# A change to a kernel

A Trainium2 kernel in raw Bass. Each change is traced through the code before it is run; then its result is given, and at the end why.

## The reference

~~~python
import numpy as np
import jax
import jax.numpy as jnp
def _softmax(x, axis=-1):
    return jax.nn.softmax(x, axis=axis)
def _gelu(x):
    return jax.nn.gelu(x, approximate=True)
def _silu(x):
    return jax.nn.silu(x)
def _sigmoid(x):
    return jax.nn.sigmoid(x)
def _layernorm(x, axis=-1, eps=1e-05):
    m = jnp.mean(x, axis=axis, keepdims=True)
    v = jnp.var(x, axis=axis, keepdims=True)
    return (x - m) / jnp.sqrt(v + eps)
def _scatter_add(tgt, idx, src, axis=0):
    return tgt.at[idx].add(src)
def _segment_sum(src, seg, n):
    return jax.ops.segment_sum(src, seg, n)
kernel_name = 'mk_prb_d1_jaxref_r8_658770'
def setup_inputs(seed: int=0):
    np.random.seed(seed)
    _w = jnp.asarray
    def _L0_attn_setup():
        import jax, jax.numpy as jnp
        import numpy as np
        import itertools
        B, T, C, H = (2, 256, 128, 8)
        HD = C // H
        def _head_dirs():
            signs = [-1.0, 1.0]
            tri = np.array(list(itertools.product(signs, repeat=3)), dtype=np.float32)
            tri = tri / np.linalg.norm(tri, axis=1, keepdims=True)
            return jnp.asarray(tri[:H])
        key = jax.random.key(seed)
        ks = jax.random.split(key, 5)
        w = lambda k, sh: jax.random.normal(k, sh, dtype=jnp.float32) * 0.02
        return {'x': jax.random.normal(ks[0], (B, T, C), dtype=jnp.float32), 'Wq': w(ks[1], (H * 3, C)), 'Wk': w(ks[2], (H * 3, C)), 'Wv': w(ks[3], (C, C)), 'Wo': w(ks[4], (C, C)), 'scale': jnp.asarray(1.0 / np.sqrt(3.0), dtype=jnp.float32)}
    _L0_attn_in = _L0_attn_setup()
    def _L0_ffn_setup():
        import jax, jax.numpy as jnp
        import numpy as np
        def _bitlinear(x, w_latent):
            scale = jax.lax.stop_gradient(jnp.clip(jnp.mean(jnp.abs(w_latent), axis=1, keepdims=True), 1e-05, None))
            tern = jnp.clip(jnp.round(w_latent / scale), -1.0, 1.0)
            w = w_latent + jax.lax.stop_gradient(tern - w_latent)
            return x @ (w * scale).T
        key = jax.random.key(seed)
        ks = jax.random.split(key, 6)
        dim, hidden, rank = (128, 512, 16)
        B, S = (4, 512)
        x = jax.random.normal(ks[0], (B, S, dim), dtype=jnp.float32)
        w_fc = 0.02 * jax.random.normal(ks[1], (hidden, dim), dtype=jnp.float32)
        w_proj = 0.02 * jax.random.normal(ks[2], (dim, hidden), dtype=jnp.float32)
        u = 0.02 * jax.random.normal(ks[3], (hidden, rank), dtype=jnp.float32)
        v = 0.02 * jax.random.normal(ks[4], (rank, dim), dtype=jnp.float32)
        fast_b = jax.random.normal(ks[5], (rank, rank), dtype=jnp.float32)
        gate = jnp.float32(0.05)
        return {'x': x, 'fast_b': fast_b, 'w_fc': w_fc, 'w_proj': w_proj, 'u': u, 'v': v, 'gate': gate}
    _L0_ffn_in = _L0_ffn_setup()
    _d = {'L0_attn_x': _L0_attn_in['x'], 'L0_attn_Wq': _L0_attn_in['Wq'], 'L0_attn_Wk': _L0_attn_in['Wk'], 'L0_attn_Wv': _L0_attn_in['Wv'], 'L0_attn_Wo': _L0_attn_in['Wo'], 'L0_attn_scale': _L0_attn_in['scale'], 'L0_ffn_fast_b': _L0_ffn_in['fast_b'], 'L0_ffn_w_fc': _L0_ffn_in['w_fc'], 'L0_ffn_w_proj': _L0_ffn_in['w_proj'], 'L0_ffn_u': _L0_ffn_in['u'], 'L0_ffn_v': _L0_ffn_in['v'], 'L0_ffn_gate': _L0_ffn_in['gate']}
    _x0 = _d['L0_attn_x']
    _d['L0_attn_x'] = jax.random.normal(jax.random.fold_in(jax.random.key(seed), 1), (2, 1024, 128), dtype=_x0.dtype)
    del _x0
    return _d
def reference(L0_attn_x, L0_attn_Wq, L0_attn_Wk, L0_attn_Wv, L0_attn_Wo, L0_attn_scale, L0_ffn_fast_b, L0_ffn_w_fc, L0_ffn_w_proj, L0_ffn_u, L0_ffn_v, L0_ffn_gate):
    def _L0_attn_ref(x, Wq, Wk, Wv, Wo, scale):
        import jax, jax.numpy as jnp
        import numpy as np
        import itertools
        B, T, C, H = (2, 256, 128, 8)
        HD = C // H
        def _head_dirs():
            signs = [-1.0, 1.0]
            tri = np.array(list(itertools.product(signs, repeat=3)), dtype=np.float32)
            tri = tri / np.linalg.norm(tri, axis=1, keepdims=True)
            return jnp.asarray(tri[:H])
        Bb, Tt, Cc = x.shape
        dirs = _head_dirs()
        q3 = (x @ Wq.T).reshape(Bb, Tt, H, 3).transpose(0, 2, 1, 3)
        k3 = (x @ Wk.T).reshape(Bb, Tt, H, 3).transpose(0, 2, 1, 3)
        v = (x @ Wv.T).reshape(Bb, Tt, H, HD).transpose(0, 2, 1, 3)
        q_on_dir = jnp.einsum('bhtd,hd->bht', q3, dirs)
        k_on_dir = jnp.einsum('bhtd,hd->bht', k3, dirs)
        scores = jnp.einsum('bhtd,bhsd->bhts', q3, k3) * scale + q_on_dir[..., :, None] * k_on_dir[..., None, :]
        causal = jnp.tril(jnp.ones((Tt, Tt), dtype=bool))
        scores = jnp.where(causal, scores, -jnp.inf)
        attn = jax.nn.softmax(scores, axis=-1)
        out = jnp.einsum('bhts,bhsd->bhtd', attn, v)
        out = out.transpose(0, 2, 1, 3).reshape(Bb, Tt, Cc)
        return out @ Wo.T
    def _L0_ffn_ref(x, fast_b, w_fc, w_proj, u, v, gate):
        import jax, jax.numpy as jnp
        import numpy as np
        def _bitlinear(x, w_latent):
            scale = jax.lax.stop_gradient(jnp.clip(jnp.mean(jnp.abs(w_latent), axis=1, keepdims=True), 1e-05, None))
            tern = jnp.clip(jnp.round(w_latent / scale), -1.0, 1.0)
            w = w_latent + jax.lax.stop_gradient(tern - w_latent)
            return x @ (w * scale).T
        h = _bitlinear(x, w_fc) + gate * (x @ v.T @ fast_b.T @ u.T)
        r = jnp.maximum(h, 0.0)
        return _bitlinear(r * r, w_proj)
    x = L0_attn_x
    xn = _layernorm(x, axis=-1)
    x = x + _L0_attn_ref(xn, L0_attn_Wq, L0_attn_Wk, L0_attn_Wv, L0_attn_Wo, L0_attn_scale) + _L0_ffn_ref(xn, L0_ffn_fast_b, L0_ffn_w_fc, L0_ffn_w_proj, L0_ffn_u, L0_ffn_v, L0_ffn_gate)
    return x
_drawn_inputs = setup_inputs
def setup_inputs(seed=0):
    import zlib
    import numpy as np
    out = dict(_drawn_inputs(seed))
    spreads = {}
    factors = {'L0_attn_Wq': 8.0,
     'L0_attn_Wk': 8.0,
     'L0_attn_Wv': 8.0,
     'L0_attn_Wo': 8.0,
     'L0_ffn_fast_b': 8.0,
     'L0_ffn_w_fc': 4.266,
     'L0_ffn_w_proj': 3.242,
     'L0_ffn_u': 8.0,
     'L0_ffn_v': 8.0}
    for name, (base, spread) in spreads.items():
        noise = np.random.default_rng([zlib.crc32(name.encode()), seed]).standard_normal(out[name].shape)
        drawn = base * np.exp(spread * noise) if base else spread * noise
        out[name] = jnp.asarray(drawn.astype(out[name].dtype))
    for name, factor in factors.items():
        out[name] = (out[name] * factor).astype(out[name].dtype)
    return out
~~~

## The kernel

This version passes the check below. Parts that the changes do not touch are left out, as marked.

~~~python
import concourse.bass as bass
from concourse import mybir
from contextlib import ExitStack
import numpy as np
B, T, C, H = 2, 1024, 128, 8
HD = C // H
HID, RANK = 512, 16
P = 128
NT = B * T // P
TPB = T // P
HG = 4
G = H // HG
CH = 512
NCH = T // CH
TPC = CH // P
NC = B * G * NCH
HC = HID // P
FP = HC // 2
NPART = 3
NQ = 3 * H
MROW = 3 * NPART * NPART
NEG = -1.0e30
LN_EPS = 1e-05
MIN_SCALE = 1e-05
PSLOTS = 5
TICK, WARM = 3.41, 1.275
VB, AB = 3, 2
CID, CMASK = 0, P
CDIR = 2 * P
CONE = CDIR + NQ
C16 = CONE + 2
HID16, HMASK16, HSEL16 = 0, P, 2 * P
HEND = HSEL16 + 8 * P
CEND = C16 + HEND // 2
def constants():
    k = np.zeros((P, CEND), np.float32)
    k[:, CID:CID + P] = np.eye(P)
    k[:, CMASK:CMASK + P] = np.where(np.arange(P)[None, :] > np.arange(P)[:, None], NEG, 0.0)
    sel = np.zeros((P, 8 * P), np.float32)
    for g in range(G):
        for j in range(HG):
            for i in range(NPART):
                for n in range(NPART):
                    for d in range(3):
                        col = 32 * j + 3 * (NPART * i + n) + d
                        comp = 3 * (HG * g + j) + d
                        for side, part, row in ((0, i, comp), (1, n, NQ + comp)):
                            low = part == 2
                            at = ((2 * side + low) * G + g) * P + col
                            sel[row + (64 if low else 64 * part), at] = 1.0
    signs = np.array([[-1.0 if not (h >> (2 - d)) & 1 else 1.0 for d in range(3)] for h in range(H)], np.float32)
    dirs = signs / np.linalg.norm(signs, axis=1, keepdims=True)
    for h in range(H):
        k[3 * h:3 * h + 3, CDIR + 3 * h:CDIR + 3 * h + 3] = np.outer(dirs[h], dirs[h])
    for j in range(HG):
        k[32 * j + MROW:32 * j + MROW + NPART, CONE] = 1.0
    halves = np.concatenate([k[:, CID:CID + P], k[:, CMASK:CMASK + P], sel], axis=1)
    k[:, C16:] = np.ascontiguousarray((halves.view(np.uint32) >> 16).astype(np.uint16)).view(np.float32)
    return k
CHUNKS = [(0, 0, 0), (0, 1, 0), (0, 0, 1), (0, 1, 1), (1, 0, 1), (1, 1, 1), (1, 0, 0), (1, 1, 0)]
def coords(c):
    return CHUNKS[c]
def quarter(b, chunk):
    return b * NCH + chunk
def closing(q):
    return max(c for c in range(NC) if quarter(coords(c)[0], coords(c)[2]) == q)
def max_units(c):
    chunk = coords(c)[2]
    first = TPC * chunk
    groups = [(0, [(first + n, 0, CH)]) for n in range(TPC)] if chunk else []
    groups += [(chunk, [(first, 0, P), (first + 1, P, 2 * P)])]
    groups += [(chunk, [(first + n, 0, (n + 1) * P)]) for n in range(2, TPC)]
    return [(half, pair, tiles) for half, tiles in groups for pair in range(HG // 2)]
def steps(c):
    chunk = coords(c)[2]
    out = []
    for j in range(TPC * (chunk + 1)):
        first = max(0, P * (j - TPC * chunk))
        out.append((j, first, CH - first))
    return out
def diagonal(c, step):
    return steps(c)[step][0] >= TPC * coords(c)[2]
STEP0 = [sum(len(steps(k)) for k in range(c)) for c in range(NC + 1)]
QUARTERS = B * NCH
LAST = quarter(coords(NC - 1)[0], coords(NC - 1)[2])
LAST_ST = ("st", NC - 1, len(steps(NC - 1)) - 1, 1)
STEPS = [(c, n) for c in range(NC) for n in range(len(steps(c)))]
CLOSED = sorted(range(QUARTERS), key=closing)
def spec(item):
    kind, c = item[0], item[1]
    behind = [(kind, c - 1)] if kind in ("var", "std", "xn", "xT", "qk", "mid", "low", "v") and c else []
    if kind == "x":
        return 0, None, "dma", (3.3, 6.0, 10.5, 11.0)[c], []
    if kind == "fc":
        return 0, None, "dma", (5.5, 8.0)[c], []
    if kind == "mix":
        return 0, None, "dve", 0.2, [("fc", 0)]
    if kind == "weights":
        return {"wqk": (0.4, "v", "dve", 0.15, [("mix", 0)]), "wvo": (0.3, "v", "dve", 0.4, []),
                "lora_u": (0.3, "v", "dve", 0.6, []), "lora_b": (0.9, "v", "dve", 0.65, [("weights", "lora_u")]),
                "w1": (1.8, "v", "dve", 0.6, [("weights", "lora_b"), ("ternary", 0)]),
                "w2": (0.45, "v", "dve", 0.6, [("ternary", 1)])}[c]
    if kind == "ternary":
        return 0, None, "pool", 5.2, [("signs", c)]
    if kind == "signs":
        return 0, None, "dve", (2.5, 2.0)[c], [("fc", c)]
    if kind == "var":
        return 0, None, "dve", 1.5, [("x", c)] + behind
    if kind == "std":
        return 0, None, "act", 0.25, [("var", c if c == 0 else QUARTERS - 1)] + behind
    if kind == "rstd":
        return 0, None, "dve", 1.0, [("std", c)]
    if kind == "xn":
        return (0, None, "dve", 1.1, [("rstd", 0)]) if c == 0 else (0, None, "pool", 1.4, [("rstd", 1)] + behind)
    if kind == "xT":
        return 0.43, "a", "act", 0.5, [("xn", c)] + behind
    if kind == "qk":
        return 0.86, "v", "dve", 1.2, [("xT", c), ("weights", "wqk")] + behind + \
            ([("mid", c - 2), ("low", c - 2)] if c >= 2 else [])
    if kind == "mid":
        return 0, None, "act", 0.53, [("qk", c)] + behind
    if kind == "low":
        return (0, None, "dve", 0.65, [("mid", c)] + behind) if c == 0 else (0, None, "pool", 1.3, [("mid", c)] + behind)
    if kind == "sel":
        return 0.86, "a", "act", 1.1, [("low", c)]
    if kind == "v":
        return 0.86, "a", "act", 0.5, [("xT", c), ("weights", "wvo")] + behind
    if kind == "ffn":
        return 1.72, "a", "act", 0.93, [("weights", "w1"), ("xT", c // FP)]
    if kind == "square":
        return 0, None, "pool", 1.95, [("ffn", c)]
    if kind == "y0":
        return 0.88, "a" if item[2] == 0 else None, None, 0, \
            [("weights", "w2"), LAST_ST] + [("square", c * FP + j) for j in range(FP)]
    if kind == "y":
        if c == LAST:
            return 0.45, None, "dve", 0.35, [("oB", c)] + [("y0", c, n) for n in range(TPC)]
        return 2.2, "v", "dve", 0.35, [("oB", c), ("weights", "w2")] + [("square", c * FP + j) for j in range(FP)]
    if kind == "oB":
        return 0.43, "v", "dve", 0.6, [("oT", closing(c))]
    b, g, chunk = coords(c)
    if kind == "max":
        half, pair, tiles = max_units(c)[item[2]]
        deps = [("sel", quarter(b, k), g) for k in range(chunk + 1)] + ([("prep", c - 2)] if c >= 2 else [])
        keys = sum(k for _, _, k in tiles)
        return keys / 2400 + 0.003, "v", "dve", (0.115 if half == chunk else 0.08) * len(tiles) + keys / 960, deps
    if kind == "top":
        return 0, None, "dve", 0.15, [("max", c, len(max_units(c)) - 1)]
    if kind == "prep":
        return 0, None, "pool", 1.3, [("top", c)] + ([("maxT", c - 2)] if c >= 2 else [])
    if kind == "maxT":
        return 0.22, "v", "dve", 0.6, [("prep", c)]
    if kind == "st":
        step, pair = item[2:]
        n, cols = STEP0[c] + step, steps(c)[step][2]
        deps = [("maxT", c)]
        if n >= PSLOTS:
            deps.append(("pv",) + STEPS[n - PSLOTS])
        return cols / 2400 + 0.003, "a", "act", \
            0.075 + 2 * cols / 1200 + (1.3 if item[1:] == (0, 0, 0) else 0), deps
    if kind == "pv":
        deps = [("st", c, item[2], 1)] + [("v", quarter(b, k)) for k in range(chunk + 1)]
        if item[2] == 0 and c >= 1:
            deps.append(("ocopy", c - 1))
        return 4 * steps(c)[item[2]][2] / 2400 + 0.02, None, None, 0, deps
    if kind == "ocopy":
        return 0, None, "act", 0.5, [("pv", c, len(steps(c)) - 1)] + ([("oT", c - 2)] if c >= 2 else [])
    assert kind == "oT"
    return 0.43, "v", "dve", 0.65, [("ocopy", c)]
IDLE = {("weights", "wqk"): 12, ("xT", 0): 7, ("qk", 0): 2, ("sel", 0, 0): 6}
SWITCH, ISSUE = 0.09, 0.05
PASSED = {"maxima": 0.75, "scores": 0.8, "values": -3.9, "first": -0.5, "second": -0.3, "norms": 0.25, "tokens": 0.5, "later": 0.5,
          "hidden": 0.7, "project": 1.05, "maxima_T": 0.9, "sums": 0.8, "outs": 0.65}
LEADS = {"maxima": 0.18, "later": 0.95, "hidden": 0.89}
def schedule():
    maxima, scores, sums, outs = [], [], [], []
    for c in range(NC):
        maxima += [("max", c, u) for u in range(len(max_units(c)))] + [("top", c), ("prep", c)]
        for n in range(len(steps(c))):
            scores += [("st", c, n, 0), ("st", c, n, 1)]
        sums += [("pv", c, n) for n in range(len(steps(c)))] + [("ocopy", c)]
        outs.append(("oT", c))
        q = quarter(coords(c)[0], coords(c)[2])
        if c == closing(q):
            outs += [("oB", q)] + [("y", q, half) for half in range(2)]
    begun = [("y0", LAST, n) for n in range(TPC)]
    sums = sums[:-2] + [begun[0]] + sums[-2:] + [begun[1], outs[-4], begun[2], outs[-3], begun[3]] + outs[-2:]
    outs = outs[:-4]
    def prologue(q):
        return [("xT", q), ("qk", q), ("mid", q), ("low", q)] + [("sel", q, g) for g in range(G)] + [("v", q)]
    opening = [("x", q) for q in range(QUARTERS)] + [("fc", 0), ("fc", 1)] \
        + [("var", 0), ("std", 0), ("rstd", 0), ("xn", 0), ("mix", 0), ("weights", "wqk"), ("xT", 0), ("signs", 0),
           ("qk", 0), ("mid", 0), ("low", 0), ("ternary", 0), ("sel", 0, 0)]
    norms = [("var", q) for q in range(1, QUARTERS)] + [("std", 1), ("rstd", 1)]
    tokens = [("xn", q) for q in range(1, QUARTERS)]
    early = [prologue(0)[5:], prologue(1)]
    late_tokens = [x for q in range(NCH, QUARTERS) for x in prologue(q)]
    hidden = [("weights", "lora_u"), ("weights", "lora_b"), ("weights", "w1")]
    project = [("signs", 1), ("ternary", 1), ("weights", "w2")]
    for f in range(QUARTERS * FP):
        hidden += [("ffn", f), ("square", f)]
    order, done = [], {}
    tick = [0.0, 0.0, False]
    array = {"mode": "full", "next": 1.3, "ends": [1.3] * HG}
    clock = {"dve": 0.0, "act": 0.0, "pool": 0.0}
    banks = {"v": [0.0] * VB, "a": [0.0] * AB}
    count = {"v": 0, "a": 0}
    def slots(item):
        return 2 if item[0] == "max" else 1
    def begins(item):
        kind = item[0]
        mode = {"max": "row", "st": "row", "pv": "column"}.get(kind, "full")
        pair = max_units(item[1])[item[2]][1] if kind == "max" else item[3] if kind == "st" else None
        groups = list(range(HG)) if pair is None else [2 * pair, 2 * pair + 1]
        at = max([array["next"]] + [array["ends"][h] for h in groups])
        if mode != array["mode"]:
            at = max(array["ends"]) + SWITCH
        return at, mode, groups
    def start(item):
        pe, ring, reader, cost, deps = spec(item)
        if any(d not in done for d in deps):
            return None
        at = max([0.0] + [done[d] for d in deps])
        if pe:
            at = max(at, begins(item)[0])
            if ring:
                for n in range(slots(item)):
                    at = max(at, banks[ring][(count[ring] + n) % len(banks[ring])])
        elif reader != "dma":
            at = max(at, clock[reader])
        return at
    def run(at, work):
        while work > 1e-9:
            while at >= tick[0] + TICK:
                tick[:] = tick[0] + TICK, 0.0, tick[1] >= WARM
            slow = 1 if tick[2] else 2
            part = min(work, (tick[0] + TICK - at) / slow)
            tick[1] += part
            at += part * slow
            work -= part
        return at
    def place(item):
        pe, ring, reader, cost, deps = spec(item)
        if item in IDLE:
            array["next"] = run(max(array["ends"]), IDLE[item] * 0.2135)
            array["ends"] = [array["next"]] * HG
        at = start(item)
        order.append(item)
        if pe:
            _, array["mode"], groups = begins(item)
            end = run(at, pe)
            array["next"] = at + ISSUE * len(groups)
            if item[0] == "st" and diagonal(*item[1:3]):
                end = run(end + SWITCH, 2 * P / 2400 + 0.006)
                array["mode"], array["next"], groups = "full", end, range(HG)
            for h in groups:
                array["ends"][h] = end
            at = end + 0.2
        for _ in range(slots(item)):
            if reader and reader != "dma":
                at = clock[reader] = max(clock[reader], at) + cost
            elif reader:
                at += cost
            if ring:
                banks[ring][count[ring] % len(banks[ring])] = at + 0.1
                count[ring] += 1
        done[item] = at + 0.1
    streams = {"maxima": maxima, "scores": scores, "values": [("weights", "wvo")], "first": early[0],
               "second": early[1], "norms": norms, "later": late_tokens, "tokens": tokens, "hidden": hidden,
               "project": project, "maxima_T": [("maxT", c) for c in range(NC)], "sums": sums, "outs": outs}
    for item in opening:
        place(item)
    works = {name: sum(spec(x)[0] + spec(x)[3] for x in stream) for name, stream in streams.items()}
    left = dict(works)
    def late(name):
        ahead = left["scores"] / works["scores"] - left[name] / works[name]
        return PASSED[name] + (20.0 if name in LEADS and ahead > LEADS[name] else 0.0)
    while any(streams.values()):
        best = None
        for name, stream in streams.items():
            if stream and (at := start(stream[0])) is not None:
                at += late(name)
                if best is None or at < best[0]:
                    best = (at, name)
        assert best is not None, streams
        item = streams[best[1]].pop(0)
        left[best[1]] -= spec(item)[0] + spec(item)[3]
        place(item)
    return order
ORDER = schedule()
VEC_UNITS = [y for x in ORDER if spec(x)[1] == "v" for y in ([x + (0,), x + (1,)] if x[0] == "max" else [x])]
ACT_UNITS = [x for x in ORDER if spec(x)[1] == "a"]
VEC_AT = {x: n for n, x in enumerate(VEC_UNITS)}
ACT_AT = {x: n for n, x in enumerate(ACT_UNITS)}
SEL_AT = {x: n for n, x in enumerate(x for x in ORDER if x[0] == "sel")}
def build(nc, x, Wq, Wk, Wv, Wo, scale, fast_b, w_fc, w_proj, u, v, gate, consts, out):
    f32, bf16 = mybir.dt.float32, mybir.dt.bfloat16
    ALU, ACT, AX = mybir.AluOpType, mybir.ActivationFunctionType, mybir.AxisListType
    ctx = ExitStack()
    with ctx:
        def sb(name, shape, dt=f32):
            return ctx.enter_context(nc.sbuf_tensor(name, shape, dt))
        def ps(name, shape):
            return ctx.enter_context(nc.psum_tensor(name, shape, f32))
        def sem(name):
            return ctx.enter_context(nc.semaphore(name))
        x_sb = sb("x_sb", [P, NT, C])
        xn = sb("xn", [P, NT, C])
        xnT = sb("xnT", [P, B * T])
# ... lines 310 to 333 left out
        V = sb("V", [P, NT, H, 32])
# ... lines 335 to 337 left out
        M16 = sb("M16", [P, 2, TPC, HG, 32], bf16)
        oT = sb("oT", [P, 2, CH])
        inv = sb("inv", [P, 2, TPC, HG])
        on, onT = sb("on", [P, QUARTERS, TPC, G, HG, HD]), sb("onT", [P, QUARTERS, CH])
# ... lines 342 to 346 left out
        ld_x = [sem(f"ld_x{i}") for i in range(4)]
        ld_id, ld_k, ld_16, ld_mask, ld_qk, ld_vo, ld_fc, ld_pj, ld_lora = (
            sem(n) for n in ("ld_id", "ld_k", "ld_16", "ld_mask", "ld_qk", "ld_vo", "ld_fc", "ld_pj", "ld_lora"))
        v_full, v_free, a_full, a_free = (sem(n) for n in ("v_full", "v_free", "a_full", "a_free"))
        o_copied = sem("o_copied")
# ... lines 352 to 363 left out
        def _(sp):
            xv = x.rearrange("b (n p) c -> p (b n) c", p=P)
            ov = out.rearrange("b (n p) c -> p (b n) c", p=P)
            def load_tokens(q):
                sp.dma_start(x_sb[:, TPC * q:TPC * (q + 1), :], xv[:, TPC * q:TPC * (q + 1), :]).then_inc(ld_x[q], 16)
            load_tokens(0)
            sp.dma_start(k_sb[:, CID:CID + P], consts[:, CID:CID + P]).then_inc(ld_id, 16)
            sp.dma_start(k_sb[:, CDIR:C16], consts[:, CDIR:C16]).then_inc(ld_k, 16)
            sp.dma_start(k_sb[:, C16:CEND], consts[:, C16:CEND]).then_inc(ld_16, 16)
# ... lines 373 to 396 left out
            def link(ins):
                chain[0] += 1
                ins.then_inc(pool_chain, 1)
                pool.wait_ge(pool_chain, chain[0])
# ... lines 401 to 452 left out
        def _(dve):
            chain = [0]
            def link(ins):
                chain[0] += 1
                ins.then_inc(dve_chain, 1)
                dve.wait_ge(dve_chain, chain[0])
            def filled(unit):
                dve.wait_ge(v_full, VEC_AT[unit] + 1)
                return vbank[VEC_AT[unit] % VB]
            for item in ORDER:
# ... lines 463 to 474 left out
                elif kind == "mix":
                    dve.wait_ge(ld_qk, 48)
                    dve.wait_ge(ld_id, 16)
                    dve.wait_ge(ld_k, 16)
                    nc.vector.scalar_tensor_tensor(out=mix[:, :], in0=k_sb[0:NQ, CID:CID + NQ],
# ... lines 480 to 579 left out
                                                             op0=ALU.mult, op1=ALU.min)
                    else:
                        ins = nc.vector.tensor_scalar(nmax[:, c % 2, :, :], pm[:, c % 2, 0, :, :], -1.0, None, ALU.mult)
                    ins.then_inc(maxima_ready, 1)
                elif kind == "maxT":
                    b, g, chunk = coords(item[1])
                    q = Qr[:, g, b * T + chunk * CH:b * T + (chunk + 1) * CH]
                    src = filled(item)
                    nc.vector.tensor_tensor(q, src[:, :], q, ALU.add).then_inc(v_free, 1)
                elif kind == "oT":
                    c = item[1]
                    b, g, chunk = coords(c)
                    o = filled(item)[:, :].rearrange("p (n h r) -> p n h r", n=TPC, h=HG)
                    link(nc.vector.reciprocal(inv[:, c % 2, :, :], o[:, :, :, HD]))
                    nc.vector.tensor_tensor(on[:, quarter(b, chunk), :, g, :, :], o[:, :, :, 0:HD],
                                            inv[:, c % 2, :, :, None].to_broadcast([P, TPC, HG, HD]),
                                            ALU.mult).then_inc(v_free, 1)
                elif kind == "oB":
                    src = filled(item)
                    nc.vector.tensor_copy(onT[:, item[1], :], src[:, :]).then_inc(v_free, 1)
                elif kind == "y":
                    _, q, half = item
                    t0, n = q * TPC + half * TPC // 2, TPC // 2
                    if q != LAST:
                        src, done = filled(item)[:, 0:n * P], v_free
                    else:
                        dve.wait_ge(last_full, half + 1)
                        src, done = abank[ACT_AT[("y0", LAST, 0)] % AB][:, half, 0:n * P], last_summed
                    nc.vector.tensor_tensor(y_sb[:, t0:t0 + n, :], src.rearrange("p (n c) -> p n c", n=n),
                                            x_sb[:, t0:t0 + n, :], ALU.add).then_inc(done, 1)
        @block.scalar
        def _(act):
            def filled(unit):
                act.wait_ge(a_full, ACT_AT[unit] + 1)
                return abank[ACT_AT[unit] % AB]
            act.dma_start(Wq_sb[:, :], Wq).then_inc(ld_qk, 16)
            act.dma_start(Wk_sb[:, :], Wk).then_inc(ld_qk, 16)
            act.dma_start(scale_c[:, :], scale.to_broadcast([NQ, 1])).then_inc(ld_qk, 16)
            for item in ORDER:
                kind = item[0]
                if kind == "std":
                    s = slice(0, TPC) if item[1] == 0 else slice(TPC, NT)
                    act.wait_ge(var_ready, 1 if item[1] == 0 else QUARTERS)
                    nc.scalar.activation(std[:, s], var[:, s], ACT.Sqrt).then_inc(std_ready, 1)
                elif kind == "xT":
                    src = filled(item)
                    nc.scalar.copy(xnT[:, item[1] * CH:(item[1] + 1) * CH], src[:, 0, :]).then_inc(a_free, 1)
                elif kind == "qk":
                    q = item[1]
                    act.wait_ge(v_full, VEC_AT[item] + 1)
                    if q == 0:
                        act.wait_ge(parts_zero, 1)
                    nc.scalar.copy(part_hm[0:2 * NQ, q * CH:(q + 1) * CH],
                                   vbank[VEC_AT[item] % VB][0:2 * NQ, :]).then_inc(hi_ready, 1)
                elif kind == "mid":
                    q = item[1]
                    cols = slice(q * CH, (q + 1) * CH)
                    act.wait_ge(v_free, VEC_AT[("qk", q)] + 1)
                    nc.scalar.copy(part_hm[64:64 + 2 * NQ, cols], res[64:64 + 2 * NQ, q % 2, :]).then_inc(mid_ready, 1)
                elif kind == "sel":
                    _, q, g = item
                    cols = slice(q * CH, (q + 1) * CH)
                    act.wait_ge(keys_full, SEL_AT[item] + 1)
                    keys = abank[ACT_AT[item] % AB][:, 1, :]
                    nc.scalar.activation(Kr[:, g, cols], keys, ACT.Identity,
                                         bias=k_sb[:, CONE:CONE + 1]).then_inc(k_rows, 1)
                    nc.scalar.copy(Qr[:, g, cols], filled(item)[:, 0, :]).then_inc(a_free, 1)
                elif kind == "v":
                    q = item[1]
                    src = filled(item)
                    if q == 0:
                        act.wait_ge(ones_ready, 1)
                    nc.scalar.copy(V[:, q * TPC:(q + 1) * TPC, :, 0:HD],
                                   src[:, 0, :].rearrange("p (n h d) -> p n h d", h=H, d=HD)).then_inc(a_free, 1)
                elif kind == "ffn":
                    q, j = item[1] // FP, 2 * (item[1] % FP)
                    src = filled(item)
                    nc.scalar.activation(r2[:, j:j + 2, q * CH:(q + 1) * CH], src[:, :, :],
                                         ACT.Relu).then_inc(a_free, 1)
                elif kind == "st":
                    _, c, step, pair = item
                    n = STEP0[c] + step
                    cols = steps(c)[step][2]
                    if n >= PSLOTS and pair == 0:
                        act.wait_ge(pv_done, n - PSLOTS + 1)
                    src = filled(item)
                    nc.scalar.activation(Pr[:, n % PSLOTS, 2 * pair:2 * pair + 2, 0:cols], src[:, :, 0:cols],
                                         ACT.Exp).then_inc(a_free, 1)
                elif kind == "ocopy":
                    c = item[1]
                    act.wait_ge(pv_done, STEP0[c + 1])
                    if c >= 2:
                        act.wait_ge(v_full, VEC_AT[("oT", c - 2)] + 1)
                    nc.scalar.copy(oT[:, c % 2, :], obank[:, :]).then_inc(o_copied, 1)
        @block.tensor
        def _(pe):
            def empty(unit):
                if unit in VEC_AT:
                    n = VEC_AT[unit]
                    if n >= VB:
                        pe.wait_ge(v_free, n - VB + 1)
                    return vbank[n % VB]
                n = ACT_AT[unit]
                if n >= AB:
                    pe.wait_ge(a_free, n - AB + 1)
                return abank[n % AB]
            def vec_read(unit):
                pe.wait_ge(v_free, VEC_AT[unit] + 1)
            def act_read(unit):
                pe.wait_ge(a_free, ACT_AT[unit] + 1)
            def hidden_part(o, q, n, first):
                t = (q * TPC + n) * P
                at = n % 2 * P
                for j in range(HC):
                    nc.tensor.matmul(o[:, at:at + P], r2[:, j, t:t + P], w2T[:, j, :],
                                     start=j == 0 and first, stop=False)
            def keep_clock(n):
                zeros = mask_row[:, 0:CH // 2].bitcast(bf16)
                for _ in range(n):
                    nc.tensor.matmul(obank[:, :], zeros[:, 0:P], zeros, start=True, stop=True)
            pe.wait_ge(mask_zero, 1)
            for item in ORDER:
                kind = item[0]
                if item in IDLE:
                    keep_clock(IDLE[item])
                if kind == "weights":
                    o = empty(item)
                    if item[1] == "wqk":
                        pe.wait_ge(ld_id, 16)
                        pe.wait_ge(ld_qk, 48)
                        pe.wait_ge(mix_ready, 1)
                        nc.tensor.matmul(o[:, 0:NQ], Wq_sb[:, :], mix[:, :], start=True, stop=True)
                        last = nc.tensor.matmul(o[:, NQ:2 * NQ], Wk_sb[:, :], k_sb[0:NQ, CID:CID + NQ],
                                                start=True, stop=True)
                    elif item[1] == "wvo":
                        pe.wait_ge(ld_vo, 32)
                        nc.tensor.transpose(o[:, 0:P], Wv_sb[:, :], ident)
                        last = nc.tensor.transpose(o[:, P:2 * P], Wo_sb[:, :], ident)
                    elif item[1] == "lora_u":
                        pe.wait_ge(ld_lora, 64)
                        for j in range(HC):
                            last = nc.tensor.transpose(o[0:RANK, j * P:(j + 1) * P], u_sb[:, j, :], ident)
                    elif item[1] == "lora_b":
                        vec_read(("weights", "lora_u"))
                        last = nc.tensor.matmul(o[0:RANK, :], fb_sb[:, :], uT[:, :], start=True, stop=True)
                    elif item[1] == "w1":
                        pe.wait_ge(w1_ready, 1)
                        vec_read(("weights", "lora_b"))
                        for j in range(HC):
                            nc.tensor.matmul(o[:, j * P:(j + 1) * P], wfc_sb[:, j, :], ident, start=True, stop=False)
                            last = nc.tensor.matmul(o[:, j * P:(j + 1) * P], v_sb[:, :], loraB[:, j * P:(j + 1) * P],
                                                    start=False, stop=True)
                    else:
                        pe.wait_ge(w2_ready, 1)
                        for j in range(HC):
                            last = nc.tensor.transpose(o[:, j * P:(j + 1) * P], wpj_sb[:, j * P:(j + 1) * P], ident)
                    last.then_inc(v_full, 1)
                elif kind == "xT":
                    q = item[1]
                    o = empty(item)
                    pe.wait_ge(xn_ready, q + 1)
                    if q == 0:
                        pe.wait_ge(ld_id, 16)
                    for n in range(TPC):
                        last = nc.tensor.transpose(o[:, 0, n * P:(n + 1) * P], xn[:, q * TPC + n, :], ident)
                    last.then_inc(a_full, 1)
                elif kind == "qk":
                    q = item[1]
                    o = empty(item)
                    act_read(("xT", q))
                    vec_read(("weights", "wqk"))
                    nc.tensor.matmul(o[0:2 * NQ, :], wqkT[:, :], xnT[:, q * CH:(q + 1) * CH], start=True,
                                     stop=True).then_inc(v_full, 1)
                elif kind == "sel":
                    _, q, g = item
                    cols = slice(q * CH, (q + 1) * CH)
                    o = empty(item)
                    pe.wait_ge(ld_16, 16)
                    pe.wait_ge(mid_ready, q + 1)
                    pe.wait_ge(lo_ready, q + 1)
                    for side in (1, 0):
                        nc.tensor.matmul(o[:, side, :], sel16[:, 2 * side * G + g, :], part_hm[:, cols],
                                         start=True, stop=False)
                        last = nc.tensor.matmul(o[:, side, :], sel16[:, (2 * side + 1) * G + g, :],
                                                part_lo[:, cols], start=False, stop=True)
                        last.then_inc(keys_full if side else a_full, 1)
                elif kind == "v":
                    q = item[1]
                    o = empty(item)
                    act_read(("xT", q))
                    vec_read(("weights", "wvo"))
                    for n in range(TPC):
                        t = slice((q * TPC + n) * P, (q * TPC + n + 1) * P)
                        last = nc.tensor.matmul(o[:, 0, n * P:(n + 1) * P], xnT[:, t], wvoT[:, 0, :],
                                                start=True, stop=True)
                    last.then_inc(a_full, 1)
                elif kind == "ffn":
                    q, j = item[1] // FP, 2 * (item[1] % FP)
                    o = empty(item)
                    vec_read(("weights", "w1"))
                    act_read(("xT", q))
                    for k in range(2):
                        last = nc.tensor.matmul(o[:, k, :], w1T[:, (j + k) * P:(j + k + 1) * P],
                                                xnT[:, q * CH:(q + 1) * CH], start=True, stop=True)
                    last.then_inc(a_full, 1)
                elif kind == "max":
                    c = item[1]
                    b, g, chunk = coords(c)
                    half, pair, tiles = max_units(c)[item[2]]
                    if item[2] == 0:
                        act_read(("sel", quarter(b, chunk), g))
                        pe.wait_ge(k_rows, SEL_AT[("sel", quarter(b, chunk), g)] + 1)
                    o = [empty(item + (n,)) for n in range(2)]
                    k0 = b * T + half * CH
                    for i, at, keys in tiles:
                        q0 = b * T + i * P
                        for n in range(2):
                            r = slice(32 * (2 * pair + n), 32 * (2 * pair + n) + 32)
                            last = nc.tensor.matmul(o[n][:, at:at + keys], Qr[r, g, q0:q0 + P], Kr[r, g, k0:k0 + keys],
                                                    start=True, stop=True)
                            if i == tiles[-1][0]:
                                last.then_inc(v_full, 1)
                elif kind == "maxT":
                    c = item[1]
                    o = empty(item)
                    pe.wait_ge(prep_ready, c + 1)
                    for n in range(TPC):
                        last = nc.tensor.matmul(o[:, n * P:(n + 1) * P],
                                                M16[:, c % 2, n, :, :].rearrange("p j r -> p (j r)"), ident16[:, :],
                                                start=True, stop=True)
                    last.then_inc(v_full, 1)
                elif kind == "st":
                    _, c, step, pair = item
                    b, g, chunk = coords(c)
                    j, first, cols = steps(c)[step]
                    o = empty(item)
                    if step == 0 and pair == 0:
                        vec_read(("maxT", c))
                    q0 = b * T + chunk * CH + first
                    k0 = b * T + j * P
                    for n in range(2):
                        h = 2 * pair + n
                        r = slice(32 * h, 32 * h + 32)
                        last = nc.tensor.matmul(o[:, n, 0:cols], Kr[r, g, k0:k0 + P], Qr[r, g, q0:q0 + cols],
                                                start=True, stop=not diagonal(c, step))
                    if diagonal(c, step):
                        for n in range(2):
                            last = nc.tensor.matmul(o[:, n, 0:P], mask16[:, :], ident16[:, :], start=False, stop=True)
                    last.then_inc(a_full, 1)
                elif kind == "pv":
                    _, c, step = item
                    b, g, chunk = coords(c)
                    j, first, cols = steps(c)[step]
                    n = STEP0[c] + step
                    if step == 0:
                        act_read(("v", quarter(b, chunk)))
                        if c:
                            pe.wait_ge(o_copied, c)
                    act_read(("st", c, step, 1))
                    for h in range(HG):
                        last = nc.tensor.matmul(obank[32 * h:32 * h + 32, first:CH],
                                                V[:, b * TPB + j, HG * g + h, :], Pr[:, n % PSLOTS, h, 0:cols],
                                                start=step == 0, stop=step == len(steps(c)) - 1)
                    last.then_inc(pv_done, 1)
                elif kind == "oT":
                    c = item[1]
                    o = empty(item)
                    pe.wait_ge(o_copied, c + 1)
                    for n in range(TPC):
                        last = nc.tensor.transpose(o[:, n * P:(n + 1) * P], oT[:, c % 2, n * P:(n + 1) * P], ident)
                    last.then_inc(v_full, 1)
                elif kind == "oB":
                    q = item[1]
                    o = empty(item)
                    vec_read(("oT", closing(q)))
                    for n in range(TPC):
                        last = nc.tensor.transpose(o[:, n * P:(n + 1) * P],
                                                   on[:, q, n, :, :, :].rearrange("p g h d -> p (g h d)"), ident)
                    last.then_inc(v_full, 1)
                elif kind == "y0":
                    _, q, n = item
                    if n == 0:
                        last_pair = empty(item)
                        vec_read(("weights", "w2"))
                        pe.wait_ge(r2_ready, (q + 1) * FP)
                    hidden_part(last_pair[:, n // 2, :], q, n, first=n % 2 == 0)
                elif kind == "y":
                    _, q, half = item
                    o = last_pair[:, half, :] if q == LAST else empty(item)
                    vec_read(("oB", q))
                    vec_read(("weights", "w2"))
                    pe.wait_ge(r2_ready, (q + 1) * FP)
                    for n in range(2 * half, 2 * half + 2):
                        if q != LAST:
                            hidden_part(o, q, n, first=True)
                        at = n % 2 * P
                        last = nc.tensor.matmul(o[:, at:at + P], onT[:, q, n * P:(n + 1) * P],
                                                wvoT[:, 1, :], start=False, stop=q != LAST or n % 2 == 1)
                    last.then_inc(last_full if q == LAST else v_full, 1)
_INS = ["L0_attn_x", "L0_attn_Wq", "L0_attn_Wk", "L0_attn_Wv", "L0_attn_Wo", "L0_attn_scale", "L0_ffn_fast_b",
        "L0_ffn_w_fc", "L0_ffn_w_proj", "L0_ffn_u", "L0_ffn_v", "L0_ffn_gate"]
def kernel(**inputs):
# ... lines 882 to 887 left out
    for name in _INS:
# ... lines 889 to 892 left out
        args.append(nc.dram_tensor(f"in_{name}", a.shape, _mybir.dt.from_np(a.dtype), kind="ExternalInput").ap())
    k = constants()
    arrays["in_consts"] = k
    args.append(nc.dram_tensor("in_consts", k.shape, _mybir.dt.float32, kind="ExternalInput").ap())
    args.append(nc.dram_tensor("out_y", (B, T, C), _mybir.dt.float32, kind="ExternalOutput").ap())
# ... lines 898 to 901 left out
~~~

## The check

Each version is built for the chip and then run in the instruction-level simulator with its race detector on. The run must end, and the outputs must be finite and agree with the reference within bounds. A version can fail by a data race, a semaphore race, a deadlock, NaN or inf, wrong values, a read of memory that it has not written, or a refusal by the build. The simulator fills memory that was never written with NaN and refuses most reads of bytes that still belong to an earlier tile.

## Change 1, to the kernel above

~~~diff
--- before.py
+++ after.py
@@ -169,9 +169,9 @@
     return 0.43, "v", "dve", 0.65, [("ocopy", c)]
 IDLE = {("weights", "wqk"): 12, ("xT", 0): 7, ("qk", 0): 2, ("sel", 0, 0): 6}
 SWITCH, ISSUE = 0.09, 0.05
-PASSED = {"maxima": 0.75, "scores": 0.8, "values": -3.9, "first": -0.5, "second": -0.3, "norms": 0.25, "tokens": 0.5, "later": 0.5,
-          "hidden": 0.7, "project": 1.05, "maxima_T": 0.9, "sums": 0.8, "outs": 0.65}
-LEADS = {"maxima": 0.18, "later": 0.95, "hidden": 0.89}
+PASSED = {'maxima': 0.66, 'scores': 0.8, 'values': -13.11, 'first': 1.35, 'second': 0.76, 'norms': -0.39, 'tokens': -8.52, 'later': 0.87, 'hidden': 1.25,
+          'project': 1.1, 'maxima_T': 0.53, 'sums': 0.97, 'outs': 1.12}
+LEADS = {'maxima': 0.36, 'later': 1.2, 'hidden': 0.53}
 def schedule():
     maxima, scores, sums, outs = [], [], [], []
     for c in range(NC):
~~~

### Trace

1. Only two tables change. `PASSED` gets new offsets for all streams except "scores"; notably sums goes 0.8 to 0.97, outs 0.65 to 1.12, first to 1.35, second to 0.76. `LEADS` becomes maxima 0.36, later 1.2, hidden 0.53. No buffer, shape or semaphore is edited, but `ORDER`, `VEC_AT`, `ACT_AT` and `SEL_AT` are recomputed. All engines' instruction order and bank assignments (VB=3, AB=2) may move.

2. Can a new order deadlock generally? `place` runs an item only when every dep from `spec` is in `done`, and ring counts derive from the same `ORDER`. v_free and a_free waits name earlier ring units. The general case closes; danger lies where code relies on an order that `spec` does not state.

3. Can sel(0,1) fall behind sel(1,1), with first at 1.35 and second at 0.76? The max code waits only on `("sel", quarter(b, chunk), g)`. Unit c=3 needs sel(0,1) too, but maxima of c=1 precede it on the PE and waited for sel(0,1). For batch 1, one stream orders quarters 2 and 3. `k_rows` and `keys_full` use `SEL_AT`. This closes.

4. Can v(1) run before v(0), skipping `ones_ready`? "v" is in the `behind` list, so v(0) is first. pv of c=2 needs v(0) as well; pv of c=0 already waited for it. This closes.

5. Can an "a" unit follow y0? y0 never increments a_full, so a later ffn would wait for ever. `LAST_ST` covers scores; ffn 6 and 7 are not deps of y0. The hidden penalty ends at latest once 47% of scores work is done, so these should be placed well before c=7 ends.

6. Does oT(6) have to precede oB(2)? c=6 is (1,0,0) and c=7 is (1,1,0), both quarter 2. oT(6) alone writes `on[:, 2, :, 0, ...]`. oB(2) on the PE does `vec_read(("oT", closing(q)))`, closing = 7. Its dep in `spec` is also only oT(7). oT(7) depends on ocopy(7), which depends on oT(5). Nothing states oT(6) before oT(7). `outs[-4]` and `outs[-3]` (oT(7), oB(2)) live in sums; oT(6) is last in outs, behind oB(3) and two y(3) items of 2.2 each.

7. Which wins the tail? A score's start follows its bank, roughly one activation behind ACT's clock, while ocopy starts at that clock; scores (0.8) starve ocopy(5) until the five P slots run out at st(7,1), if maxT(7) is ready. Setting ocopy(5) done at 0.1: pv(6,0), key 1.07, beats oT(5), key 1.22. pv(6,1..3), st(7,1) and st(7,2) follow before oT(5).

8. Continue: pv(7,0), pv(7,1) and pv(7,2) each likely beat the next item of outs, since 0.97 is under 0.09 + 1.12. y0(0), pv(7,3), ocopy(7), y0(1) and oT(7) likely follow before outs is through. Then y0(2), then likely oB(2). oT(6) still sits behind y(3,0) and y(3,1) in `outs`. With the old numbers (outs 0.65 under sums 0.8) ties went to outs, and oT(5) preceded pv(6,0).

9. What follows? The PE transposes `on[:, 2, n, :, :, :]` with group 0 unwritten. oT(6) is later in the PE's own order, so its VectorE write cannot come first; `vec_read` counts only units up to oT(7). The Trainium skill's PSUM page says matmuls start and complete in program order. The read meets never-written bytes, NaN in the simulator.

10. Weighing: the order in step 8 is a rough estimate and ignores filler from hidden work and clock ticks, so it is likely rather than certain. All other places close. The forecast is a read of unwritten `on` in oB(2); if the order survives, the riskiest access is that same read, then held only by the order of the list.

Verdict before the run: it reads memory that it has not written, or goes out of bounds (chance of passing: 42 in 100).

### Result

The version produced NaN or inf.

~~~text
NonfiniteError: vbank0 has 32768 nan elements, 50%
~~~

## Trying a fix

Step 6 found this: `oB(2)` can precede `oT(6)`. A `vbank0` of 128 by 512 holds 65536 elements; its 64 group-0 rows make the message's 32768, 50%. A repair must place `oT(6)` before `oT(7)`, in `spec`, so that the printed `vec_read` on `closing(q)` covers both.

~~~diff
--- before.py
+++ after.py
@@ -167,5 +167,5 @@
         return 0, None, "act", 0.5, [("pv", c, len(steps(c)) - 1)] + ([("oT", c - 2)] if c >= 2 else [])
     assert kind == "oT"
-    return 0.43, "v", "dve", 0.65, [("ocopy", c)]
+    return 0.43, "v", "dve", 0.65, [("ocopy", c)] + ([("oT", c - 1)] if c else [])
 IDLE = {("weights", "wqk"): 12, ("xT", 0): 7, ("qk", 0): 2, ("sel", 0, 0): 6}
 SWITCH, ISSUE = 0.09, 0.05
~~~

`oT(7)` now waits in the scheduler for `oT(6)`, so `VEC_AT` ranks it later and the existing count wait in `oB(2)` covers both groups. `outs` can reach `oT(6)` through `oB(3)` and `y(3)` without anything from the blocked tail of `sums`, so no cycle arises. All buffers and offsets stay. The remaining risk is a hidden second fault, such as an `ffn` after `y0`, or an unprinted store wait; both look unlikely. Chance of passing: 88 in 100.

The patched version passed the check.

The pass bears out that `oB(2)` had come ahead of `oT(6)`, and the edge, which holds `oB(2)` back through `oT(7)`, cures it; the patched version was not run on a chip. "A repair must place `oT(6)` before `oT(7)`" is too strong: `oB` could name both in `spec`, with a matching `vec_read`. The edge gives up placing `oT(7)` ahead of `y(3)`; the tables of the change stay.

## Why change 1 failed

The rule comes from the code: `on[:, 2]` is complete only after both `oT(6)` and `oT(7)`, so the generated order has to put both ahead of a reader, and the reader's waits have to cover both. Before the change only the order that `schedule()` happened to produce protected these lines. A chip would be harmed (not run): the PE's own order puts `oT(6)` after `oB(2)`, so batch 1, chunk 0 would use leftover bytes.

The trace in hindsight. The forecast of failure and its cause were right, though the verdict named the read of unwritten `on`, and the report names the NaN that this read left in the bank that receives the data; step 9 had said "NaN in the simulator". Step 6 decided it, by finding that nothing states `oT(6)` before `oT(7)`; step 9 followed it to the transposes, and both hold.

Steps 7 and 8 rest on an estimate from an assumed start that leaves out filler work. The message cannot confirm that timeline, but half a bank of NaN and the pass of the patched version settle the doubt about which of `oT(6)` and `oB(2)` came first.

To carry over. When scheduling weights change in a generated instruction order, check that each reader's dependencies, or the fixed order of one list, cover every producer of its buffer, above all where items of one list are moved into another stream.
